# A change to a kernel

A Trainium2 kernel in raw Bass. Each change is traced through the code before it is run; then its result is given, and at the end why.

## The inputs

From the reference program:

~~~python
kernel_name = 'mk_decoder_postln_d1_seqx_r8_1fca56'
~~~

The reference program's inputs, by name, type and shape:

~~~text
x: float32 [32, 64, 512]
ctx_4096: float32 [32, 64, 512]
L0_attn_freqs_cos: float32 [1, 64]
L0_attn_freqs_sin: float32 [1, 64]
L0_attn_wq: float32 [4096, 512]
L0_attn_wk: float32 [1024, 512]
L0_attn_wv: float32 [1024, 512]
L0_attn_wo: float32 [512, 4096]
L0_attn_k_cache: float32 [128, 32, 8, 128]
L0_attn_v_cache: float32 [128, 32, 8, 128]
L0_attn_block_idx: int32 [16]
L0_xattn_Wq: float32 [512, 4096]
L0_xattn_bq: float32 [4096]
L0_xattn_Wkv: float32 [512, 2048]
L0_xattn_bkv: float32 [2048]
L0_xattn_Wo: float32 [4096, 512]
L0_xattn_bo: float32 [512]
L0_ffn_W: float32 [512, 512]
L0_ffn_b: float32 [512]
L0_ffn_A: float32 [8, 512, 16]
L0_ffn_B: float32 [8, 16, 512]
L0_ffn_p_scores: float32 [8]
~~~

## The kernel

This version passes the check below. Parts that the changes do not touch are left out, as marked.

~~~python
import concourse.bass as bass
from concourse import mybir
from contextlib import ExitStack
F32 = mybir.dt.float32
F32R = mybir.dt.float32r
I32 = mybir.dt.int32
U32 = mybir.dt.uint32
ALU = mybir.AluOpType
ACT = mybir.ActivationFunctionType
AX = mybir.AxisListType
D = 512
T = 2048
NT = T // 128
NC = D // 128
NH = 32
G = 8
HD = 128
KEYS = 576
HALF = KEYS // 2
SCALE = float(HD) ** -0.5
LN_EPS = 1e-5
E_R = 128
class Count:
    def __init__(self, h):
        self.h, self.n = h, 0
class Queue:
    def __init__(self):
        self.ops, self.seen = [], {}
    def wait(self, *tokens):
        for t in tokens:
            if t is None:
                continue
            if isinstance(t, list):
                self.wait(*t)
                continue
            c, v = t
            if self.seen.get(id(c), 0) < v:
                self.seen[id(c)] = v
                self.ops.append(lambda e, h=c.h, v=v: e.wait_ge(h, v))
    def do(self, fn, count=None, by=1):
        if count is None:
            self.ops.append(fn)
            return None
        self.ops.append(lambda e: fn(e).then_inc(count.h, by))
        count.n += by
        return (count, count.n)
    def run(self, e):
        for op in self.ops:
            op(e)
def decoder_kernel(nc, x, ctx_in, fcos, fsin, wq, wk, wv, wo, k_cache, v_cache, block_idx,
                   xWq, xbq, xWkv, xbkv, xWo, xbo, fW, fb, fA, fB, fp, out):
    with ExitStack() as top:
        pe, dve, act, pool, sp = Queue(), Queue(), Queue(), Queue(), Queue()
        def sem(name):
            return Count(top.enter_context(nc.semaphore(name)))
        def sb(name, shape, dt=F32, scope=top):
            return scope.enter_context(nc.sbuf_tensor(name, shape, dt))
        def pair(name, shape, scope=top):
            return sb(name + "h", shape, F32R, scope), sb(name + "l", shape, F32R, scope)
        def f(ap):
            return ap.bitcast(F32)
# ... lines 62 to 64 left out
        bank = [top.enter_context(nc.psum_tensor(f"bank{i}", [128, 512], F32)) for i in range(2)]
        big = [top.enter_context(nc.psum_tensor(f"big{i}", [128, 2, 512], F32)) for i in range(3)]
# ... lines 67 to 86 left out
        c_kv = sem("c_kv")
# ... lines 88 to 107 left out
        c_add = sem("c_add")
        c_ln = sem("c_ln")
        c_lna = sem("c_lna")
        c_bo = sem("c_bo")
# ... lines 112 to 115 left out
        c_ffa = sem("c_ffa")
        c_ffd = sem("c_ffd")
        c_out = sem("c_out")
        ident = sb("ident", [128, 128])
        xacc = sb("xacc", [128, NT, D])
# ... lines 121 to 125 left out
        xTh, xTl = pair("xT", [128, NC, T])
        wqh, wql = pair("wqT", [128, 4, NC, 128])
        wkvh, wkvl = pair("wkvT", [128, NC, 128])
        raw = sb("raw", [128, 3, 512])
        t_id0 = pool.do(lambda e: e.memset(ident[:, :], 0.0), c_init)
        pool.wait(t_id0)
        t_id = pool.do(lambda e: e.affine_select(
            out=ident[:, :], in_=ident[:, :], compare_op=ALU.not_equal, fill=1.0, base=0,
            pattern=[[-1, 128]], channel_multiplier=1), c_init)
        t_x = []
        def load_x(q):
            w = 1 if q == 0 else 4
            for a in range(4 * q, 4 * q + 4, w):
                t = sp.do(lambda e, a=a: e.dma_start(
                    xacc[:, a:a + w, :], xf[128 * a:128 * a + 128 * w, :].rearrange("(t p) d -> p t d", p=128)),
                    c_x[a if q == 0 else q + 3], 16)
                t_x.extend([t] * w)
        def products(dst, terms, count, first=True, final=True):
            tok = None
            for i, (a, b) in enumerate(terms):
                end = i == len(terms) - 1
                tok = pe.do(lambda e, a=a, b=b, s=first and i == 0, z=final and end:
                            e.matmul(dst, a, b, start=s, stop=z), count if end else None)
            return tok
        def split3(ah, al, bh, bl):
            return [(ah, bh), (ah, bl), (al, bh)]
        def transposes(dst, srcs, count):
            tok = None
            for i, s in enumerate(srcs):
                tok = pe.do(lambda e, i=i, s=s: e.transpose(dst[:, 128 * i:128 * i + 128], s, ident[:, :]),
                            count if i == len(srcs) - 1 else None)
            return tok
        def hi_lo(src, hi, lo, t_src, t_free, c_hi, c_lo):
            act.wait(t_src, t_free)
            a = act.do(lambda e: e.activation(hi, src, ACT.Copy), c_hi)
            dve.wait(a)
            return dve.do(lambda e: e.tensor_tensor(lo, src, f(hi), ALU.subtract), c_lo)
        t_stat = {}
        def ln_stats(tiles, t_in):
            a, b = tiles[0], tiles[-1] + 1
            dve.wait(t_in)
            for tt in tiles:
                t = dve.do(lambda e, tt=tt: e.bn_stats(stat[:, tt, :], xacc[:, tt, :]), c_ln)
            dve.wait(t)
            for tt in tiles:
                t = dve.do(lambda e, tt=tt: e.bn_aggr(mv[:, tt, :], stat[:, tt, :]), c_ln)
            dve.wait(t)
            t = dve.do(lambda e: e.tensor_scalar(mv[:, a:b, 1], mv[:, a:b, 1], LN_EPS, None, ALU.add), c_ln)
            for tt in tiles:
                t_stat[tt] = t
        t_rstd = {}
        def ln_root(tiles):
            a, b = tiles[0], tiles[-1] + 1
            act.wait([t_stat[t] for t in tiles])
            t = act.do(lambda e: e.activation(rstd[:, a:b], mv[:, a:b, 1], ACT.Sqrt), c_lna)
            for tt in tiles:
                t_rstd[tt] = t
        def ln_rows(tiles):
            a, b = tiles[0], tiles[-1] + 1
            dve.wait([t_rstd[t] for t in tiles])
            t = dve.do(lambda e: e.reciprocal(rstd[:, a:b], rstd[:, a:b]), c_ln)
            dve.wait(t)
            for tt in tiles:
                t = dve.do(lambda e, tt=tt: e.tensor_scalar(
                    xacc[:, tt, :], xacc[:, tt, :], mv[:, tt, 0:1], rstd[:, tt:tt + 1],
                    ALU.subtract, ALU.mult), c_ln)
            return t
        one = ExitStack()
# ... lines 194 to 198 left out
        v4a, v4b = sb("v4a", [128, 2, 128], F32R, one), sb("v4b", [128, 2, 128], F32R, one)
        vtmp = sb("vtmp", [64, 128], F32R, one)
        P = sb("P", [128, 8, KEYS + 64], F32, one)
        pth, ptl = pair("pt", [128, 2, 512], one)
        qTh, qTl = pair("qT", [128, 2, 512], one)
        oh, ol = pair("oT", [128, 3, 512], one)
        cosb = sb("cosb", [128, 64], F32, one)
        sinb = sb("sinb", [128, 64], F32, one)
        ccol = sb("ccol", [128, 2], F32, one)
        cs2 = sb("cs2", [128, 1], F32, one)
        bidx = sb("bidx", [128, 4], I32, one)
        prow = sb("prow", [128, 1], I32, one)
        prowf = sb("prowf", [128, 1], F32, one)
        idx0 = sb("idx0", [128, 4], F32, one)
        idx = sb("idx", [128, G, 4], I32, one)
        nmx = sb("nmx", [128, 8], F32, one)
        rsum = sb("rsum", [128, 8], F32, one)
        rrec = sb("rrec", [128, 8], F32, one)
        load_x(0)
        bi = block_idx.rearrange("(k a) -> a k", a=4)
        for a in range(4):
            t_c = sp.do(lambda e, a=a: e.dma_start(
                bidx[32 * a:32 * a + 32, :], bi[a:a + 1, :].to_broadcast([32, 4]), allow_slow_non_contiguous=True), c_cst, 16)
        sp.do(lambda e: e.dma_start(cosb[:, :], fcos.to_broadcast([128, 64])), c_cst, 16)
        sp.do(lambda e: e.dma_start(sinb[:, :], fsin.to_broadcast([128, 64])), c_cst, 16)
        for i, v in enumerate((fcos, fsin)):
            t_c = sp.do(lambda e, i=i, v=v: e.dma_start(
                ccol[:, i:i + 1], v.rearrange("a (d o) -> (a d) o", o=1).unsqueeze(1).to_broadcast([64, 2, 1]),
                allow_slow_non_contiguous=True),
                c_cst, 16)
        t_row = t_id
        for a in range(4):
            pool.wait(t_row)
            t_row = pool.do(lambda e, a=a: e.iota(prow[32 * a:32 * a + 32, :], [[0, 1]], base=0,
                                                  channel_multiplier=8), c_init)
        def constants():
            dve.wait(t_c, t_row)
            t = dve.do(lambda e: e.tensor_copy(prowf[:, :], prow[:, :]), c_kvd)
            dve.wait(t)
            t = dve.do(lambda e: e.tensor_scalar(idx0[:, :], bidx[:, :], 256.0, prowf[:, 0:1], ALU.mult, ALU.add), c_kvd)
            dve.wait(t)
            for g in range(G):
                t_idx = dve.do(lambda e, g=g: e.tensor_scalar(idx[:, g, :], idx0[:, :], float(g), None, ALU.add), c_kvd)
            t = dve.do(lambda e: e.tensor_scalar(cosb[:, :], cosb[:, :], SCALE, None, ALU.mult), c_kvd)
            t = dve.do(lambda e: e.tensor_scalar(sinb[:, :], sinb[:, :], SCALE, None, ALU.mult), c_kvd)
            t = dve.do(lambda e: e.tensor_tensor(ccol[:, :], ccol[:, :], ccol[:, :], ALU.mult), c_kvd)
            dve.wait(t)
            t = dve.do(lambda e: e.tensor_tensor(cs2[:, :], ccol[:, 0:1], ccol[:, 1:2], ALU.add), c_kvd)
            dve.wait(t)
            t_rot = dve.do(lambda e: e.tensor_scalar(cs2[:, :], cs2[:, :], SCALE, None, ALU.mult), c_kvd)
            return t_idx, t_rot
        t_v4 = t_row
        for b in range(2):
            pool.wait(t_v4)
            t_v4 = pool.do(lambda e, b=b: e.memset(f(v4b[64:128, b, :]), 0.0), c_init)
        kc_v = k_cache.rearrange("n b h d -> (n b h) d")
# ... lines 255 to 265 left out
        def raw_slot():
            s = raw_n[0] % len(raws)
            raw_n[0] += 1
            sp.wait(raw_free[s])
            return s
        def load_raw(dst_view, src):
            s = raw_slot()
            return s, sp.do(lambda e: e.dma_start(dst_view(raws[s]), src), c_raw[s], 16)
        def load_bias():
            s = raw_slot()
            sp.do(lambda e: e.dma_start(raws[s][0:32, 0:128], xbq.rearrange("(h d) -> h d", d=128)), c_raw[s], 16)
            return s, sp.do(lambda e: e.dma_start(raws[s][32:48, 0:128], xbkv.rearrange("(h d) -> h d", d=128)),
                            c_raw[s], 16)
        def as_rows(r):
            return r
        def as_blocks(r):
            return r.rearrange("p (o d) -> p o d", d=128)
        m_free = [None]
        pt_free, pt_n = [None, None], [0]
        def pt_bank():
            b = pt_n[0] % 2
            pt_n[0] += 1
            pe.wait(pt_free[b])
            return b, ps_pt[b][:, :]
        def weight(loaded, hi, lo, t_free):
            s, t_in = loaded
            b, ps = pt_bank()
            pe.wait(t_in, t_id)
            t = transposes(ps, [raws[s][:, 128 * c:128 * c + 128] for c in range(4)], c_wtr)
            raw_free[s] = t
            pt_free[b] = hi_lo(ps, hi, lo, t, t_free, c_whi, c_wlo)
            return pt_free[b]
        def split_weight(key, loaded, hi, lo, t_free, by_chunk=False, low=None):
            s, t_in = loaded
            blk = raws[s].rearrange("p (c d) -> p c d", d=128) if by_chunk else raws[s]
            act.wait(t_in, t_free)
            a = act.do(lambda e: e.activation(hi, blk, ACT.Copy), c_whi)
            eng, count = low or (pool, c_wlp)
            eng.wait(a)
            t_w[key] = raw_free[s] = eng.do(lambda e: e.tensor_tensor(lo, blk, f(hi), ALU.subtract), count)
        def token_tile(ps, t_bank_free, srcs, t_in, col, t_free):
            pe.wait(t_in, t_id, t_bank_free)
            t = transposes(ps, srcs, c_xtr)
            lo = hi_lo(ps.rearrange("p (c t) -> p c t", c=NC), xTh[:, :, col:col + 128],
                       xTl[:, :, col:col + 128], t, t_free, c_xhi, c_xlo)
            return t, lo
        CT = 1024
        t_w, w_done = {}, {}
        t_ct = [None] * NT
# ... lines 315 to 319 left out
        def flat(ap):
            return ap.rearrange("p c d -> p (c d)")
        def gather(g, what, dst, src, count, t_free):
            pool.wait(t_idx, t_free)
            for b in range(4):
                t = pool.do(lambda e, b=b: e.indirect_dma_start(
                    dst[:, b, :], None, src, bass.IndirectOffsetOnAxis(ap=idx[:, g, b:b + 1].bitcast(U32), axis=0)),
                    count, 16)
            state[what] = t
        def task(kind, n):
            if kind == "wq":
                return ("wq", n, lambda: load_raw(as_rows, wq_v[n]))
            if kind == "wo":
                return ("wo", n, lambda: load_raw(as_blocks, wo_v[n]))
            if kind == "wk":
                return ("wk", n, lambda: load_raw(as_rows, wk_v[n]))
            if kind == "wv":
                return ("wv", n, lambda: load_raw(as_rows, wv_v[n]))
            if kind == "xwq":
                return (kind, n, lambda: load_raw(as_blocks, wq2_v[n]))
            if kind == "xwk":
                return (kind, n, lambda: load_raw(as_blocks, wkv2_v[n]))
            if kind == "ctx":
                return (kind, n, lambda: load_raw(as_rows, cf[128 * n:128 * n + 128, :]))
            if kind == "bias":
                return (kind, n, load_bias)
            return (kind, n, lambda: None)
        def run_task(kind, n, loaded):
            if kind == "wq":
                t_wq[n] = weight(loaded, flat(wqh[:, n % 4]), flat(wql[:, n % 4]), wq_done.get(n - 4))
# ... lines 350 to 383 left out
            elif kind == "kn":
                b = n % 2
                w, ps = pt_bank()
                pe.wait(state["wk"], t_xT[0])
                terms = []
                for c in range(NC):
# ... lines 390 to 416 left out
            elif kind == "vs":
                b = n % 2
                act.wait(state["gv"], v_done.get(n - 2))
                a = act.do(lambda e: e.activation(vh[:, b], rkv[:, :, :], ACT.Copy), c_kva)
                pool.wait(a)
                t = pool.do(lambda e: e.tensor_tensor(vl[:, b], rkv[:, :, :], f(vh[:, b]), ALU.subtract), c_kvp)
                state["rkv_done"] = t
                t_v[n] = [t]
            elif kind == "xwq":
                split_weight(("wq", n), loaded, flat(wqh[:, n % 4]), flat(wql[:, n % 4]), wq_done[NH - 4 + n % 4])
            elif kind == "xwk":
                split_weight(("wk", n), loaded, flat(wkvh[:, :, :]), flat(wkvl[:, :, :]), state["wkv_done"])
            elif kind == "ctx":
                s, t_in = loaded
                w, ps = pt_bank()
                raw_free[s], t_ct[n] = token_tile(ps, None, [raws[s][:, 128 * c:128 * c + 128] for c in range(NC)],
                                                  t_in, CT + 128 * n, t_qp[125])
                pt_free[w] = t_ct[n]
            elif kind == "bias":
                s, t_in = loaded
                w, ps = pt_bank()
                pe.wait(t_in, t_id)
                raw_free[s] = t = pe.do(lambda e: e.transpose(ps[:, 0:48], raws[s][0:48, 0:128], ident[0:48, 0:48]),
                                        c_xtr)
                dve.wait(t)
                state["bqk"] = pt_free[w] = dve.do(lambda e: e.tensor_copy(bqk[:, :], ps[:, 0:48]), c_kvd)
            elif kind == "xt":
                w, ps = pt_bank()
                _, t_xT[n // 4] = token_tile(ps, None, [xacc[:, n, 128 * c:128 * c + 128] for c in range(NC)],
                                             t_x[n], 128 * n, None)
                pt_free[w] = t_xT[n // 4]
            elif kind == "stats":
                ts = list(range(2 * n, 2 * n + 2))
                ln_stats(ts, [t_addx[t] for t in ts])
        pre = [task(*a)[2]() for a in (("wq", 0), ("wq", 1), ("wk", 0))]
        for q in range(1, 4):
            load_x(q)
        banks = [ps_o, big[0][:, 0, :], big[0][:, 1, :], big[1][:, 0, :], big[1][:, 1, :]]
        bank_free, turn = [None] * 5, [0]
        def x_tiles(q):
            for tt in range(4 * q, 4 * q + 4):
                b = turn[0] % 5
                turn[0] += 1
                _, t_xT[q] = token_tile(banks[b], bank_free[b], [xacc[:, tt, 128 * c:128 * c + 128] for c in range(NC)],
                                        t_x[tt], 128 * tt, None)
                bank_free[b] = t_xT[q]
        x_tiles(0)
        t_idx, t_rot = constants()
        run_task("gk", 0, None)
        run_task("wq", 0, pre[0])
        run_task("wq", 1, pre[1])
        x_tiles(1)
        run_task("wk", 0, pre[2])
        plan = {}
        for g in range(G):
            s = 16 * g
            plan[s] = [("wo", 4 * g)]
            plan[s + 1] = [("wo", 4 * g + 1)]
            plan[s + 2] = [("wq", 4 * g + 2)]
            plan[s + 3] = [("wq", 4 * g + 3)]
            plan[s + 8] = [("wo", 4 * g + 2)]
            plan[s + 9] = [("wo", 4 * g + 3)]
            if g + 1 < G:
                plan[s + 4] = [("gk", g + 1), ("wk", g + 1)]
                plan[s + 5] = [("rot", g + 1), ("kn", g + 1), ("gv", g + 1)]
                plan[s + 6] = [("kT", g + 1)]
                plan[s + 7] = [("vs", g + 1)]
                plan[s + 10] = [("wv", g + 1)]
                plan[s + 11] = [("vn", g + 1)]
                plan[s + 12] = [("wq", 4 * g + 4)]
                plan[s + 13] = [("wq", 4 * g + 5)]
        for n, a in ((-1, ("xt", 12)), (-1, ("xt", 13)), (-1, ("xt", 14)), (-1, ("xt", 15)), (-1, ("vs", 0)),
                     (117, ("xwk", 0)), (118, ("xwq", 0)), (119, ("xwq", 1)), (122, ("bias", 0)),
                     (123, ("ctx", 0)), (124, ("ctx", 1)),
                     (125, ("xwq", 2)), (126, ("xwq", 3)),
                     (127, ("ctx", 2)), (128, ("ctx", 3))):
            plan.setdefault(n, []).append(a)
        order = [(s, a) for s in sorted(plan) for a in plan[s]]
        queue = [(s, task(*a)) for s, a in order]
        pending = {}
        nxt = [0]
        def prefetch(upto):
            while nxt[0] < len(queue) and queue[nxt[0]][0] <= upto:
                s, (kind, n, load) = queue[nxt[0]]
                pending[(kind, n)] = load()
                nxt[0] += 1
        UNITS = 128
        t_qp, t_q, t_s, t_max, t_exp, t_rec, t_p = {}, {}, {}, {}, {}, {}, {}
        t_phi, t_bank = {}, {}
        t_tr, t_plo, t_pv, t_olo, t_wod = {}, {}, {}, {}, {}
        t_addx = [None] * NT
        t_wop = {}
        def head(u):
            return 2 * (u // 8) + u % 2
        def qg(u):
            return (u % 8) // 2
        def q_pe(u, a=0, z=12):
            h, c0 = head(u), 512 * qg(u)
            pe.wait(t_wq[h], t_xT[qg(u)], m_free[0])
            terms = []
            for c in range(NC):
                terms += split3(wqh[:, h % 4, c, :], wql[:, h % 4, c, :],
                                xTh[:, c, c0:c0 + 512], xTl[:, c, c0:c0 + 512])
            t = products(ps_m, terms[a:z], c_q if z == 12 else None, first=a == 0, final=z == 12)
            if z == 12:
                wq_done[h] = t_qp[u] = t
        def q_out(u):
            t_q[u] = hi_lo(ps_m, qTh[:, u % 2], qTl[:, u % 2], t_qp[u], t_s.get(4 * (u - 2) + 3), c_qhi, c_qlo)
            m_free[0] = t_q[u]
        def s_pe(u, t):
            i, b = 4 * u + t, (head(u) // 4) % 2
            pe.wait(t_q[u], t_kT[head(u) // 4], t_kn[head(u) // 4], t_exp.get(i - 2))
            a, z = 128 * t, 128 * t + 128
            dst = ps_s[i % 2]
# ... lines 531 to 539 left out
        def s_max(u, t):
            i = 4 * u + t
            dve.wait(t_s[i])
            t_max[i] = dve.do(lambda e: e.tensor_reduce(
                nmx[:, i % 8:i % 8 + 1], ps_s[i % 2][:, :, 0:HALF], AX.XY, ALU.max, negate=True), c_max)
        def s_exp(u, t):
            i = 4 * u + t
            act.wait(t_max[i], t_tr.get(5 * (u - 2) + 4))
            t_exp[i] = act.do(lambda e: e.activation(
                P[:, i % 8, 0:KEYS].rearrange("p (k n) -> p k n", k=2), ps_s[i % 2][:, :, 0:HALF], ACT.Exp,
                bias=nmx[:, i % 8:i % 8 + 1], scale=1.0, accum_out=rsum[:, i % 8:i % 8 + 1]), c_exp)
        def s_norm(u, t):
            i = 4 * u + t
            dve.wait(t_exp[i])
            dve.do(lambda e: e.tensor_copy(P[:, i % 8, KEYS:KEYS + 64], P[:, i % 8, 512:KEYS]), c_dup)
            t_rec[i] = dve.do(lambda e: e.reciprocal(rrec[:, i % 8:i % 8 + 1], rsum[:, i % 8:i % 8 + 1]), c_rec)
            pool.wait((c_dup, c_dup.n), t_rec[i])
            t_p[i] = pool.do(lambda e: e.tensor_scalar(
                P[:, i % 8, :], P[:, i % 8, :], rrec[:, i % 8:i % 8 + 1], 1.0, ALU.mult, ALU.mult), c_p)
        def tr_pe(u, j):
            k = 5 * u + j
            b, ps = pt_bank()
            t_bank[k] = b
            for t in range(4):
                src = P[:, (4 * u + t) % 8, 128 * j:128 * j + 128]
                pe.wait(t_p[4 * u + t])
                t_tr[k] = pe.do(lambda e, t=t, src=src: e.transpose(ps[:, 128 * t:128 * t + 128], src, ident[:, :]),
                                c_tr if t == 3 else None)
        def tr_hi(u, j):
            k = 5 * u + j
            act.wait(t_tr[k], t_pv.get(k - 2))
            t_phi[k] = act.do(lambda e: e.activation(pth[:, k % 2], ps_pt[t_bank[k]][:, :], ACT.Copy), c_phi)
        def tr_lo(u, j):
            k = 5 * u + j
            dve.wait(t_phi[k])
            t_plo[k] = pt_free[t_bank[k]] = dve.do(lambda e: e.tensor_tensor(
                ptl[:, k % 2], ps_pt[t_bank[k]][:, :], f(pth[:, k % 2]), ALU.subtract), c_plo)
# ... lines 577 to 589 left out
        def o_out(u):
            t_olo[u] = hi_lo(ps_o, oh[:, u % 3], ol[:, u % 3], t_pv[5 * u + 4], t_wod.get(u - 3), c_ohi, c_olo)
        def m_bank(u, t):
            return ps_s[0][:, 0, :] if u == UNITS - 1 and t % 2 else ps_m
        def wo_pe(u, t):
            a, z, tt = 128 * t, 128 * t + 128, 4 * qg(u) + t
            pe.wait(t_olo[u], t_wo[head(u - 1)], t_wo[head(u)], m_free[0] if m_bank(u, t) is ps_m else t_exp[4 * u + 3],
                    t_addx[tt - 2] if u == UNITS - 1 and t >= 2 else None)
            terms = []
            for w in (u - 1, u):
                h = head(w)
                terms += split3(oh[:, w % 3, a:z], ol[:, w % 3, a:z], woh[:, h % 3], wol[:, h % 3])
            tok = products(m_bank(u, t), terms, c_wo)
            for w in (u - 1, u):
                t_wod[w] = tok
                wo_done[head(w)] = tok
            t_wop[tt] = tok
        def wo_add(u, t):
            tt = 4 * qg(u) + t
            dve.wait(t_wop[tt], t_addx[tt])
            t_addx[tt] = dve.do(lambda e: e.tensor_tensor(
                xacc[:, tt, :], m_bank(u, t), xacc[:, tt, :], ALU.add), c_add)
            if m_bank(u, t) is ps_m:
                m_free[0] = t_addx[tt]
        def wo_steps(u):
            w, half = (u - 1, 0) if u % 2 == 0 else (u - 2, 1)
            return [(w, 2 * half), (w, 2 * half + 1)] if 1 <= w < UNITS else []
        def real(u):
            return 0 <= u < UNITS
        q_pe(0)
        q_out(0)
        run_task("kn", 0, None)
        run_task("rot", 0, None)
        q_pe(1)
        run_task("kT", 0, None)
        run_task("gv", 0, None)
        run_task("wv", 0, task("wv", 0)[2]())
        x_tiles(2)
        run_task("vn", 0, None)
        pe.wait(bank_free)
        prefetch(1)
        on_pe = ("wq", "wo", "wk", "wv", "kn", "vn", "kT", "ctx", "xt")
        for u in range(-1, UNITS + 2):
            nxt_, cur, todo = real(u + 1), real(u), wo_steps(u)
            prefetch(u + 2)
            def new(fn, t):
                if nxt_:
                    fn(u + 1, t)
            def old(fn, j):
                if cur:
                    fn(u, j)
            def wo_do(fn, i):
                if todo:
                    fn(*todo[i])
            new(s_pe, 0)
            if real(u + 2):
                q_out(u + 2)
            old(tr_hi, 1)
            new(s_max, 0)
            old(tr_lo, 1)
            new(s_exp, 0)
            old(pv_pe, 0)
            wo_do(wo_pe, 0)
            new(s_norm, 0)
            old(tr_pe, 2)
            wo_do(wo_add, 0)
            new(s_pe, 1)
            old(tr_hi, 2)
            new(s_max, 1)
            old(tr_lo, 2)
            new(s_exp, 1)
            old(pv_pe, 1)
            old(tr_pe, 3)
# ... lines 663 to 699 left out
        def barrier(engines):
            toks = [(c, c.n) for c in counts if c.n]
            for e in engines:
                e.wait(toks)
# ... lines 704 to 709 left out
        HT = NT // 2
# ... lines 711 to 729 left out
        GG = 2 * G
        STEPS = 4 * GG
        def blocks_at(g, s):
            if s == 0:
                return [("wo", 4 * g + j) for j in range(4)]
            if g == GG - 1:
                return {1: [("fw", 0), ("fw", 1)], 2: [("fw", 2), ("fw", 3), ("fa", 0), ("fb", 0)]}.get(s, [])
            if s == 1:
                a = [("wk", g + 2)] if g + 2 < GG else []
                return a + ([("wv", g + 2), ("wv", g + 3)] if g % 2 == 0 and g + 2 < GG else [])
            if s == 2:
                return [("wq", 4 * (g + 1) + j) for j in range(4)]
            return []
        def tiles_at(g, s):
            return [HT + 2 * s, HT + 2 * s + 1] if g == G - 1 else []
        line = [("wv", 0), ("wv", 1)] + [("ctx", t) for t in range(4, HT)] + [("wk", 1)]
        for n in range(STEPS):
            line += [("ctx", t) for t in tiles_at(n // 4, n % 4)] + blocks_at(n // 4, n % 4)
# ... lines 748 to 765 left out
        def ahead(upto):
            while at[0] < min(len(line), upto):
                fetched[line[at[0]]] = load2(*line[at[0]])
                at[0] += 1
        def take(kind, n):
            assert line[at[1]] == (kind, n), (line[at[1]], kind, n)
            ahead(at[1] + len(raws))
            at[1] += 1
            return fetched.pop((kind, n))
        def load_fa():
            r = raw_slot()
            for c in range(NC):
                t = sp.do(lambda e, c=c: e.dma_start(
                    raws[r][:, 128 * c:128 * c + 128].rearrange("p (x r) -> p x r", r=16),
                    fA[:, 128 * c:128 * c + 128, :].rearrange("x p r -> p x r")), c_raw[r], 16)
            return r, t
        def wk_at(g):
            return (wkh2[:, :], wkl2[:, :]) if g % 2 else (flat(wkvh[:, :, :]), flat(wkvl[:, :, :]))
        FA = CT + 512
# ... lines 785 to 812 left out
        q_banks = ps_q + [ps_tp, ps_w, ps_sc[:, 0, :], ps_sc[:, 1, :]] + ps_ov
        ov_free = [None, None]
        def q_bank():
            b = q_turn[0] % q_ring[0]
            q_turn[0] += 1
            pe.wait(q_free[b])
            return b, q_banks[b]
        def tile_bank(tt, over):
            if over:
                pe.wait(ov_free[tt % 2])
                return ov_free, tt % 2, ps_ov[tt % 2]
            b, ps = q_bank()
            return q_free, b, ps
        t_x2 = [None] * NT
        x2_done, ct_done = [None] * 4, [None] * 4
        def ctx_tile(tt, over=False):
            s, t_in = take("ctx", tt)
            i = tt % HT
            free, b, ps = tile_bank(tt, over)
            raw_free[s], t_ct[tt] = token_tile(ps, None, [raws[s][:, 128 * c:128 * c + 128] for c in range(NC)], t_in,
                                               CT + 128 * i, ct_done[i // 2])
            free[b] = t_ct[tt]
        def x2_tile(tt, t_in, over=False):
            i = tt % HT
            free, b, ps = tile_bank(tt, over)
            t, t_x2[tt] = token_tile(ps, None, [xacc[:, tt, 128 * c:128 * c + 128] for c in range(NC)], t_in,
                                     128 * i, x2_done[i // 2])
            free[b] = t_x2[tt]
            pool.wait(t, t_bob)
            t_addx[tt] = pool.do(lambda e: e.tensor_tensor(xacc[:, tt, :], xacc[:, tt, :], bob[:, :], ALU.add), c_bo)
        t_x3, t_x3t, t_l3 = [None] * NT, [None] * NT, [None] * NT
        def normal3(tiles):
            ln_stats(tiles, [t_addx[t] for t in tiles])
            ln_root(tiles)
            t = ln_rows(tiles)
            for tt in tiles:
                t_l3[tt] = t
        def x3_tile(tt, t_free, over=False):
            free, b, ps = tile_bank(tt, over)
            t_x3t[tt], t_x3[tt] = token_tile(ps, None, [xacc[:, tt, 128 * c:128 * c + 128] for c in range(NC)],
                                             t_l3[tt], 128 * (tt % 8), t_free)
            free[b] = t_x3[tt]
        def rows2(g, s):
            return [HT * (g // G) + 2 * s, HT * (g // G) + 2 * s + 1]
        t_q2, t_k2, t_v2, t_s2, t_p2, t_pt2, t_pv2, t_o2 = {}, {}, {}, {}, {}, {}, {}, {}
        t_wo2, t_tr2 = {}, {}
        w_free = [None]
        def qproj(n, p):
            g, s = n // 4, n % 4
            c0 = 256 * s
            b, ps = q_bank()
            pe.wait([t_x2[t] for t in rows2(g, s)])
            for j in range(2):
                h = 4 * g + 2 * p + j
                pe.wait(t_w[("wq", h)])
                terms = []
                for c in range(NC):
                    terms += split3(wqh[:, h % 4, c], wql[:, h % 4, c], xTh[:, c, c0:c0 + 256], xTl[:, c, c0:c0 + 256])
                t = products(ps[:, 256 * j:256 * j + 256], terms, c_q)
                w_done[("wq", h)] = t
            x2_done[s] = t
            views = []
            act.wait(t, t_s2.get(n - 1), t_bqk)
            for j in range(2):
                h = (4 * g + 2 * p + j) % NH
                hi, lo = q2h[:, :, p, 64 * j:64 * j + 64], q2l[:, :, p, 64 * j:64 * j + 64]
                src = ps[:, 256 * j:256 * j + 256].rearrange("p (b i) -> p b i", i=64)
                views.append((hi, lo, src, bqk[:, h:h + 1]))
                a = act.do(lambda e, hi=hi, src=src, h=h: e.activation(
                    hi, src, ACT.Identity, bias=bqk[:, h:h + 1]), c_qhi)
            dve.wait(a)
            for hi, lo, src, bq in views:
                t = dve.do(lambda e, hi=hi, lo=lo, src=src, bq=bq: e.scalar_tensor_tensor(
                    lo, src, bq, f(hi), ALU.add, ALU.subtract), c_qlo)
            q_free[b] = t_q2[n] = t
        def kproj(g, s):
            c0 = CT + 256 * s
            wh, wl = wk_at(g)
            b, ps = q_bank()
            pe.wait(t_w[("wk", g)], [t_ct[t] for t in rows2(g, s)])
            terms = []
            for c in range(NC):
                w = slice(128 * c, 128 * c + 128)
                terms += split3(wh[:, w], wl[:, w], xTh[:, c, c0:c0 + 256], xTl[:, c, c0:c0 + 256])
            t = products(ps[:, 0:256], terms, c_kv)
            w_done[("wk", g)] = t
            ct_done[s] = t
            src = ps[:, 0:256].rearrange("p (b i) -> p b i", i=64)
            hi, lo = k2[:, 4 * s:4 * s + 4, 0, :], k2[:, 4 * s:4 * s + 4, 1, :]
            bk = bqk[:, 32 + g % G:33 + g % G]
            act.wait(t, t_s2.get(4 * (g - 1) + s), t_bqk)
            a = act.do(lambda e: e.activation(hi, src, ACT.Identity, bias=bk), c_kva)
            dve.wait(a)
            q_free[b] = t_k2[(g, s)] = dve.do(lambda e: e.scalar_tensor_tensor(
                lo, src, bk, f(hi), ALU.add, ALU.subtract), c_kvd)
        def vproj(g, s):
            b, ps = q_bank()
            pe.wait(t_w[("wv", g)], t_w[("wv", g + 1)], [t_ct[t] for t in rows2(g, s)])
            for i in range(2):
                a0 = CT + 256 * s + 128 * i
                terms = []
                for c in range(NC):
                    terms += split3(xTh[:, c, a0:a0 + 128], xTl[:, c, a0:a0 + 128], flat(wvh2[:, c]), flat(wvl2[:, c]))
                t = products(ps[:, 256 * i:256 * i + 256], terms, c_kv)
            w_done[("wv", g)] = w_done[("wv", g + 1)] = t
            ct_done[s] = t
# ... lines 919 to 921 left out
        def scores2(n):
            g, s = n // 4, n % 4
            pe.wait(t_q2[n], t_k2[(g, s)], t_p2.get(("add", n - 1)))
            tok = []
            for bp in range(2):
# ... lines 927 to 934 left out
            for bp in range(2):
                ab = ps_sc[:, bp, :].rearrange("p (x a k) -> p x a k", a=2, k=64)
                low = sB[:, bp].rearrange("p (x k) -> p x k", k=64)
                dst = P2[:, bp].rearrange("p (x k) -> p x k", k=64)
                act.wait(tok[bp], t_p2.get(("add", n - 1)))
                a = act.do(lambda e, low=low, ab=ab: e.activation(low, ab[:, :, 1, :], ACT.Copy), c_sub)
                dve.wait(a, t_tr2.get(n - 1))
# ... lines 942 to 952 left out
        def softmax2(n):
            pv = flat(P2[:, :, :]).rearrange("p (x k) -> p x k", k=64)
            dve.wait(t_p2[("exp", n)])
            a = dve.do(lambda e: e.tensor_reduce(sm2[:, :], pv, AX.X, ALU.add), c_sum)
            dve.wait(a)
            a = dve.do(lambda e: e.reciprocal(sm2[:, :], sm2[:, :]), c_rec)
            pool.wait(a)
            t_p2[n] = pool.do(lambda e: e.tensor_tensor(
                pv, pv, sm2[:, :].unsqueeze(2).to_broadcast([128, 8, 64]), ALU.mult), c_p)
        def turn2(n):
            pe.wait(t_p2[n], t_pt2.get(n - 1))
            t_tr2[n] = transposes(ps_tp, [flat(P2[:, :, :])[:, 128 * b:128 * b + 128] for b in range(4)], c_tr)
            t_pt2[n] = hi_lo(ps_tp, p2h[:, :], p2l[:, :], t_tr2[n], t_pv2.get(n - 1), c_phi, c_plo)
# ... lines 966 to 985 left out
        def wo2(n, i):
# ... lines 987 to 996 left out
            for j in range(4):
                pe.wait(t_w[("wo", 4 * g + j)])
                t = products(ps, split3(o2h[:, 4 * i + j], o2l[:, 4 * i + j], uh[:, j], ul[:, j]),
                             c_wo if j == 3 else None, first=j == 0, final=j == 3)
            for j in range(4):
                w_done[("wo", 4 * g + j)] = t
            t_wo2[n] = t
            dve.wait(t, t_addx[tt])
            free[b] = t_addx[tt] = dve.do(lambda e: e.tensor_tensor(
                xacc[:, tt, :], ps, xacc[:, tt, :], ALU.add), c_add)
        ps_u = bank[0][:, :]
        def low_rank_pe(q, t_free):
            c0 = 512 * (q % 2)
            pe.wait([t_x3[t] for t in range(4 * q, 4 * q + 4)], t_w[("fa", 0)], t_free, t_pt2[STEPS - 1])
            terms = []
            for c in range(NC):
                terms += split3(xTh[:, c, FA:FA + 128], xTl[:, c, FA:FA + 128],
                                xTh[:, c, c0:c0 + 512], xTl[:, c, c0:c0 + 512])
            return products(ps_u, terms, c_ff)
# ... lines 1016 to 1033 left out
        def rows(tiles):
            t = ln_rows(tiles)
            for tt in tiles:
                t_ln[tt] = t
# ... lines 1038 to 1048 left out
        for tt in (0, 1):
# ... lines 1050 to 1056 left out
        for tt in (2, 3):
# ... lines 1058 to 1062 left out
        for tt in (4, 5):
# ... lines 1064 to 1068 left out
        for n in range(STEPS):
# ... lines 1070 to 1109 left out
            if g + 1 < GG:
                kproj(g + 1, s)
                if g % 2 == 1:
                    vproj(g + 1, s)
            if not early and not last:
                for a in work[2:]:
                    weight2(*a)
            if n < 4:
                ts = [HT + 2 * n, HT + 2 * n + 1]
                ln_stats(ts, [t_addx[t] for t in ts])
                ln_root(ts)
                rows(ts)
            if g == G + 1:
                normal3(rows2(0, s))
        t_ur = low_rank_pe(0, None)
        x3_tile(4, x2_done[2])
        wo2(STEPS - 1, 0)
        wo2(STEPS - 1, 1)
        pe.wait(t_p2[("add", STEPS - 1)], ov_free, w_free)
        barrier((dve, act, pool, sp))
        two.close()
        three = ExitStack()
        fbb = sb("fbb", [128, 512], F32, three)
        uTh, uTl = pair("uT", [128, 512], three)
        z = sb("z", [128, 2, 512], F32, three)
        junk = sb("junk", [128, 2, 512], F32, three)
        nrm = sb("nrm", [128, NT, 2], F32, three)
        nz = sb("nz", [128, NT, 2], F32, three)
        gam = sb("gam", [128, NT], F32, three)
        t_fbb = sp.do(lambda e: e.dma_start(fbb[:, :], fb.rearrange("(a d) -> a d", a=1).to_broadcast([128, 512])),
                      c_fbb, 16)
        ps_z = [big[1][:, 0, :], big[1][:, 1, :]]
        ps_mm = [big[2][:, 0, :], big[2][:, 1, :], bank[1][:, :]]
        z_free, mm_free, zs_free = [None, None], [None] * 3, [None, None]
        t_u, u_free, uslot = {}, None, None
        t_zz, t_nz, t_res, x3_done = {}, {}, {}, {}
        def low_rank_out(t):
            act.wait(t, uslot, t_pcol)
            a = act.do(lambda e: e.activation(uTh[:, :], ps_u, ACT.Identity, scale=pcol[:, 0:1]), c_ffa)
            dve.wait(a)
            return dve.do(lambda e: e.scalar_tensor_tensor(
                uTl[:, :], ps_u, pcol[:, 0:1], f(uTh[:, :]), ALU.mult, ALU.subtract), c_ffd)
        def z_pe(tt):
            b, s = tt % 2, slice(128 * (tt % 8), 128 * (tt % 8) + 128)
            pe.wait(z_free[b], t_x3[tt], [t_w[("fw", o)] for o in range(4)])
            terms = []
            for c in range(NC):
                terms += split3(xTh[:, c, s], xTl[:, c, s], xTh[:, c, CT:CT + 512], xTl[:, c, CT:CT + 512])
            x3_done[tt] = products(ps_z[b], terms, c_ff)
        def z_out(tt):
            b = tt % 2
            dve.wait(x3_done[tt], zs_free[b], t_fbb)
            z_free[b] = t_zz[tt] = dve.do(lambda e: e.tensor_tensor(z[:, b, :], ps_z[b], fbb[:, :], ALU.add), c_ffd)
            pool.wait(t_zz[tt], t_x3t[tt])
            t_res[tt] = pool.do(lambda e: e.tensor_tensor(
                xacc[:, tt, :], xacc[:, tt, :], z[:, b, :], ALU.add), c_bo)
        def m_pe(tt):
            mb, us = tt % 3, slice(128 * (tt % 4), 128 * (tt % 4) + 128)
            pe.wait(t_u[tt // 4], mm_free[mb], t_w[("fb", 0)])
            return products(ps_mm[mb], split3(uTh[:, us], uTl[:, us], flat(wkvh[:, :, :]), flat(wkvl[:, :, :])), c_ff)
        def norms(tt, t):
            b, mb = tt % 2, tt % 3
            act.wait(t_zz[tt], t_nz.get(tt - 1))
            act.do(lambda e: e.activation(junk[:, 0, :], z[:, b, :], ACT.Square, accum_out=nrm[:, tt, 0:1]), c_ffa)
            act.wait(t)
            a = act.do(lambda e: e.activation(junk[:, 1, :], ps_mm[mb], ACT.Square, accum_out=nrm[:, tt, 1:2]), c_ffa)
            act.wait(a)
            t_nz[tt] = act.do(lambda e: e.activation(nz[:, tt, :], nrm[:, tt, :], ACT.Sqrt), c_ffa)
            zs_free[b] = [t_nz[tt], t_res[tt]]
        def mix(tt):
            mb = tt % 3
            n0, n1, gm = nz[:, tt, 0:1], nz[:, tt, 1:2], gam[:, tt:tt + 1]
            dve.wait(t_nz[tt])
            d = dve.do(lambda e: e.tensor_scalar(n1, n1, 1e-6, None, ALU.add), c_ffd)
            yield
            dve.wait(d)
            d = dve.do(lambda e: e.reciprocal(n1, n1), c_ffd)
            yield
            dve.wait(d)
            d = dve.do(lambda e: e.scalar_tensor_tensor(gm, n0, 0.5, n1, ALU.mult, ALU.mult), c_ffd)
            yield
            dve.wait(d)
            d = dve.do(lambda e: e.tensor_scalar(gm, gm, 1.0, None, ALU.min), c_ffd)
            yield
            dve.wait(d, t_res[tt])
            mm_free[mb] = t_addx[tt] = dve.do(lambda e: e.scalar_tensor_tensor(
                xacc[:, tt, :], ps_mm[mb], gm, xacc[:, tt, :], ALU.mult, ALU.add), c_add)
        def measure(tiles):
            a, b = tiles[0], tiles[-1] + 1
            dve.wait([t_addx[t] for t in tiles])
            for tt in tiles:
                t = dve.do(lambda e, tt=tt: e.bn_stats(stat[:, tt, :], xacc[:, tt, :]), c_ln)
                yield
            dve.wait(t)
            for tt in tiles:
                t = dve.do(lambda e, tt=tt: e.bn_aggr(mv[:, tt, :], stat[:, tt, :]), c_ln)
            yield
            dve.wait(t)
            t = dve.do(lambda e: e.tensor_scalar(mv[:, a:b, 1], mv[:, a:b, 1], LN_EPS, None, ALU.add), c_ln)
            for tt in tiles:
                t_stat[tt] = t
            ln_root(tiles)
        def finish(tiles):
            a, b = tiles[0], tiles[-1] + 1
            dve.wait([t_rstd[t] for t in tiles])
# ... lines 1215 to 1217 left out
            for tt in tiles:
                t = dve.do(lambda e, tt=tt: e.tensor_scalar(
                    xacc[:, tt, :], xacc[:, tt, :], mv[:, tt, 0:1], rstd[:, tt:tt + 1],
                    ALU.subtract, ALU.mult), c_ln)
                yield
            sp.wait(t)
            t_out.append(sp.do(lambda e: e.dma_start(
                of[128 * a:128 * b, :].rearrange("(t p) d -> p t d", p=128), xacc[:, a:b, :]), c_out, 16))
        def in_turn(*parts):
            parts = list(parts)
            while parts:
                for p in list(parts):
                    try:
                        next(p)
                    except StopIteration:
                        parts.remove(p)
        t_out = []
        u_free = t_u[0] = low_rank_out(t_ur)
        for tt in range(NT):
# ... lines 1237 to 1263 left out
        def _(e):
            sp.run(e)
        @block.gpsimd
        def _(e):
            pool.run(e)
        @block.scalar
        def _(e):
            act.run(e)
        @block.vector
        def _(e):
            dve.run(e)
        @block.tensor
        def _(e):
            pe.run(e)
_INS = ['x', 'ctx_4096', 'L0_attn_freqs_cos', 'L0_attn_freqs_sin', 'L0_attn_wq', 'L0_attn_wk', 'L0_attn_wv',
# ... lines 1279 to 1281 left out
def kernel(**inputs):
# ... lines 1283 to 1287 left out
    for name in _INS:
        a = np.ascontiguousarray(inputs[name])
        arrays[f"in_{name}"] = a
        args.append(nc.dram_tensor(f"in_{name}", a.shape, mybir.dt.from_np(a.dtype), kind="ExternalInput").ap())
    o = nc.dram_tensor("out_0", (32, 64, 512), F32, kind="ExternalOutput").ap()
# ... lines 1293 to 1296 left out
~~~

## The check

Each version is built for the chip and then run in the instruction-level simulator with its race detector on. The run must end, and the outputs must be finite and agree with the reference within bounds. A version can fail by a data race, a semaphore race, a deadlock, NaN or inf, wrong values, a read of memory that it has not written, or a refusal by the build. The simulator fills memory that was never written with NaN and refuses most reads of bytes that still belong to an earlier tile. The race detector takes semaphore waits and drains, with what follows from them, as order. Queue order serves between TensorE's matmuls and transposes, except in the row-tile case below; on another engine it does not order a compute instruction's write after an earlier compute instruction's read, whatever the distance. It also counts as data races, when nothing orders them, two engines on one PSUM bank and 32-partition quadrant, reads included; two matmuls from different row tiles of one tiling mode into one bank and quadrant; and two Pool instructions in which different Q7 cores both read or both write the same 16 partitions, the cores being counted from each operand's start partition. A wait on an engine's compute instruction covers its earlier compute instructions. Most reads of SBUF or PSUM bytes last written under another tensor's name are refused, padding included.

## Change 1, to the kernel above

~~~diff
--- before.py
+++ after.py
@@ -214,7 +214,6 @@
         nmx = sb("nmx", [128, 8], F32, one)
         rsum = sb("rsum", [128, 8], F32, one)
         rrec = sb("rrec", [128, 8], F32, one)
-        load_x(0)
         bi = block_idx.rearrange("(k a) -> a k", a=4)
         for a in range(4):
             t_c = sp.do(lambda e, a=a: e.dma_start(
@@ -448,7 +447,8 @@
             elif kind == "stats":
                 ts = list(range(2 * n, 2 * n + 2))
                 ln_stats(ts, [t_addx[t] for t in ts])
-        pre = [task(*a)[2]() for a in (("wq", 0), ("wq", 1), ("wk", 0))]
+        load_x(0)
+        pre = [task(*a)[2]() for a in (("wq", 0), ("wk", 0), ("wq", 1))]
         for q in range(1, 4):
             load_x(q)
         banks = [ps_o, big[0][:, 0, :], big[0][:, 1, :], big[1][:, 0, :], big[1][:, 1, :]]
@@ -460,13 +460,11 @@
                 _, t_xT[q] = token_tile(banks[b], bank_free[b], [xacc[:, tt, 128 * c:128 * c + 128] for c in range(NC)],
                                         t_x[tt], 128 * tt, None)
                 bank_free[b] = t_xT[q]
-        x_tiles(0)
         t_idx, t_rot = constants()
         run_task("gk", 0, None)
+        x_tiles(0)
         run_task("wq", 0, pre[0])
-        run_task("wq", 1, pre[1])
-        x_tiles(1)
-        run_task("wk", 0, pre[2])
+        run_task("wk", 0, pre[1])
         plan = {}
         for g in range(G):
             s = 16 * g
@@ -485,11 +483,12 @@
                 plan[s + 11] = [("vn", g + 1)]
                 plan[s + 12] = [("wq", 4 * g + 4)]
                 plan[s + 13] = [("wq", 4 * g + 5)]
-        for n, a in ((-1, ("xt", 12)), (-1, ("xt", 13)), (-1, ("xt", 14)), (-1, ("xt", 15)), (-1, ("vs", 0)),
+        for n, a in ((-1, ("xt", 8)), (-1, ("xt", 9)), (-1, ("xt", 10)), (-1, ("xt", 11)), (-1, ("vs", 0)),
+                     (0, ("xt", 12)), (1, ("xt", 13)), (1, ("xt", 14)), (2, ("xt", 15)),
                      (117, ("xwk", 0)), (118, ("xwq", 0)), (119, ("xwq", 1)), (122, ("bias", 0)),
                      (123, ("ctx", 0)), (124, ("ctx", 1)),
-                     (125, ("xwq", 2)), (126, ("xwq", 3)),
-                     (127, ("ctx", 2)), (128, ("ctx", 3))):
+                     (125, ("ctx", 2)), (126, ("ctx", 3)),
+                     (127, ("xwq", 2)), (128, ("xwq", 3))):
             plan.setdefault(n, []).append(a)
         order = [(s, a) for s in sorted(plan) for a in plan[s]]
         queue = [(s, task(*a)) for s, a in order]
@@ -617,17 +616,26 @@
         def real(u):
             return 0 <= u < UNITS
         q_pe(0)
+        run_task("kn", 0, None)
         q_out(0)
-        run_task("kn", 0, None)
+        run_task("wq", 1, pre[2])
         run_task("rot", 0, None)
         q_pe(1)
+        x_tiles(1)
         run_task("kT", 0, None)
         run_task("gv", 0, None)
         run_task("wv", 0, task("wv", 0)[2]())
-        x_tiles(2)
         run_task("vn", 0, None)
         pe.wait(bank_free)
         prefetch(1)
+        t_first = {}
+        def first_keys(s):
+            ps, c0 = big[s][:, 1 - s, :], CT + 256 * s
+            pe.wait(t_exp[4 * UNITS - 1], t_w[("wk", 0)], t_ct[2 * s], t_ct[2 * s + 1])
+            terms = []
+            for c in range(NC):
+                terms += split3(wkvh[:, c, :], wkvl[:, c, :], xTh[:, c, c0:c0 + 256], xTl[:, c, c0:c0 + 256])
+            t_first[s] = products(ps[:, 0:256], terms, c_kv)
         on_pe = ("wq", "wo", "wk", "wv", "kn", "vn", "kT", "ctx", "xt")
         for u in range(-1, UNITS + 2):
             nxt_, cur, todo = real(u + 1), real(u), wo_steps(u)
@@ -641,6 +649,8 @@
             def wo_do(fn, i):
                 if todo:
                     fn(*todo[i])
+            if u >= UNITS - 1 and u - UNITS + 1 < 2:
+                first_keys(u - UNITS + 1)
             new(s_pe, 0)
             if real(u + 2):
                 q_out(u + 2)
@@ -888,13 +898,17 @@
         def kproj(g, s):
             c0 = CT + 256 * s
             wh, wl = wk_at(g)
-            b, ps = q_bank()
-            pe.wait(t_w[("wk", g)], [t_ct[t] for t in rows2(g, s)])
-            terms = []
-            for c in range(NC):
-                w = slice(128 * c, 128 * c + 128)
-                terms += split3(wh[:, w], wl[:, w], xTh[:, c, c0:c0 + 256], xTl[:, c, c0:c0 + 256])
-            t = products(ps[:, 0:256], terms, c_kv)
+            if g == 0 and s in t_first:
+                b, t = (1, 4)[s], t_first[s]
+                ps = q_banks[b]
+            else:
+                b, ps = q_bank()
+                pe.wait(t_w[("wk", g)], [t_ct[t] for t in rows2(g, s)])
+                terms = []
+                for c in range(NC):
+                    w = slice(128 * c, 128 * c + 128)
+                    terms += split3(wh[:, w], wl[:, w], xTh[:, c, c0:c0 + 256], xTl[:, c, c0:c0 + 256])
+                t = products(ps[:, 0:256], terms, c_kv)
             w_done[("wk", g)] = t
             ct_done[s] = t
             src = ps[:, 0:256].rearrange("p (b i) -> p b i", i=64)
@@ -1133,6 +1147,7 @@
         uTh, uTl = pair("uT", [128, 512], three)
         z = sb("z", [128, 2, 512], F32, three)
         junk = sb("junk", [128, 2, 512], F32, three)
+        gm_m = sb("gm_m", [128, 2, 512], F32, three)
         nrm = sb("nrm", [128, NT, 2], F32, three)
         nz = sb("nz", [128, NT, 2], F32, three)
         gam = sb("gam", [128, NT], F32, three)
@@ -1191,9 +1206,17 @@
             dve.wait(d)
             d = dve.do(lambda e: e.tensor_scalar(gm, gm, 1.0, None, ALU.min), c_ffd)
             yield
-            dve.wait(d, t_res[tt])
-            mm_free[mb] = t_addx[tt] = dve.do(lambda e: e.scalar_tensor_tensor(
-                xacc[:, tt, :], ps_mm[mb], gm, xacc[:, tt, :], ALU.mult, ALU.add), c_add)
+            if tt >= NT - 3:
+                dve.wait(d, t_res[tt])
+                mm_free[mb] = t_addx[tt] = dve.do(lambda e: e.scalar_tensor_tensor(
+                    xacc[:, tt, :], ps_mm[mb], gm, xacc[:, tt, :], ALU.mult, ALU.add), c_add)
+                return
+            b = tt % 2
+            act.wait(d, t_addx[tt - 2] if tt >= 2 else None)
+            mm_free[mb] = a = act.do(lambda e: e.activation(gm_m[:, b, :], ps_mm[mb], ACT.Copy, scale=gm), c_ffa)
+            pool.wait(a)
+            t_addx[tt] = pool.do(lambda e: e.tensor_tensor(
+                xacc[:, tt, :], xacc[:, tt, :], gm_m[:, b, :], ALU.add), c_bo)
         def measure(tiles):
             a, b = tiles[0], tiles[-1] + 1
             dve.wait([t_addx[t] for t in tiles])
~~~

### Trace

1. The hunks in order.
   - Start-up: `load_x(0)` moves after the constant DMAs. The `pre` order becomes wq0, wk0, wq1. `x_tiles(0)` follows `gk`.
   - Plan: xt 8..11 go to step -1, xt 12..15 to steps 0, 1, 1, 2. ctx 2, 3 go to 125, 126 and xwq 2, 3 to 127, 128.
   - Before the loop: `kn` precedes `q_out(0)`, wq 1 runs later, and `x_tiles(1)` replaces `x_tiles(2)`. `first_keys` is new and writes `big[0][:, 1, :]` and `big[1][:, 0, :]` on c_kv. The loop calls it at u = 127 and 128.
   - `kproj` takes those products as q_banks 1 and 4.
   - `gm_m` is new, 4096 bytes per partition in scope `three`.
   - `mix`: for tt < 13 the DVE multiply-add becomes an ACT scale into `gm_m` and a Pool add.

2. Can a moved wait name a token that does not exist yet? `t_x` is still filled in the order q = 0..3, so `t_x[8]` is tile 8. wq 1 is recorded before `q_pe(1)`, which needs `t_wq[1]`. wk 0 is recorded before `kn`, which waits on `state["wk"]`. `m_free[0]` is set in `q_out(0)` before `q_pe(1)`. Every wait names a token already recorded and each queue runs in recorded order, so no cycle can form from the printed lines.

3. Is xT written before it is read? `q_pe(u)` waits on `t_xT[qg(u)]`. The first iteration, u = -1, calls `q_out(1)`, so `q_pe(u + 3)` is issued about one iteration ahead. Unit 2 needs group 1, recorded before the loop. Unit 4 needs group 2, finished by xt 11 at step -1, while `q_pe(4)` falls near iteration 1. Unit 6 needs group 3, finished by xt 15 at step 2, and `q_pe(6)` falls near iteration 3. The order holds.

4. Start-up banks: `x_tiles(0)` takes `banks` 0..3 and `x_tiles(1)` takes 4, 0, 1, 2, each after `pe.wait(t_in, t_id, t_bank_free)`. `pe.wait(bank_free)` then stands before the first scores. This closes.

5. Transposes share two pt banks, and `pt_free` for a unit's bank is set only in `tr_lo`. Steps 0, 1 and 2 now hold two, three and two tasks in `on_pe`. If they ran between a `tr_pe` and its `tr_lo`, the second could take the bank still to be read. Their place in the loop is in left-out lines, so no fault is established here.

6. Is the bank of `first_keys` free? It waits on `t_exp[511]`, the last exponential. That wait covers the earlier ACT reads, and each exponential follows its own maximum through `act.wait(t_max[i], ...)`. The last output projection writes `ps_s[0][:, 0, :]` for odd t. If `ps_s` is big[0] and big[1], as their use as start-up banks suggests, `first_keys` takes the other half of big[0] and a half of big[1].

7. Operands of `first_keys`: ctx 0, 1 are recorded at 123, 124, before u = 127. ctx 2, 3 come at 125, 126, before u = 128. Both write columns 1024..1535, after `t_qp[125]`, the last reader of that q group. xwk at step 117 fills `wkvh` and `wkvl`, and `t_w[("wk", 0)]` is waited on. These reads are ordered.

8. Are q_banks 1 and 4 the same memory? `ps_u = bank[0]` waits on `t_pt2`, and `ps_z` on big[1] waits on the scores' adds. That fits `ps_tp` as bank[0] and `ps_sc` as big[1], so index 4 would be `big[1][:, 0, :]` and index 1 the second half of big[0]. Could another `q_bank()` take bank 1 before `kproj(0, 0)` reads it? The turn order at the start of phase two is left out, so this stays a risk only.

9. xwq 2, 3 at 127 and 128 wait on `wq_done[30]` and `wq_done[31]`, which units 126 and 127 have set by then. This closes as far as printed.

10. `mix`, buffer side: ACT writes `gm_m[:, b, :]` after `t_addx[tt - 2]`, the Pool read of the same half. Pool reads it after `a`. `gm_m` is thus written under its own name first. The ACT read of `ps_mm` with a [128, 1] scale is legal, since the Trainium skill's ScalarE page allows a per-partition pointer scale. `mm_free[mb] = a` also covers the earlier ACT Square of that bank. The next matmul there is ordered.

11. `mix`, residual side. The old line was `dve.wait(d, t_res[tt])`. The new branch keeps only `act.wait(d, t_addx[tt - 2] ...)` and `pool.wait(a)`. `t_res[tt]` is a Pool instruction that reads and writes `xacc[:, tt, :]`, and the new Pool add reads and writes the same bytes. The Trainium skill's GPSIMD page states that completion gates what waits on the semaphore and does not hold back the next Pool instruction. The check likewise does not let Pool's queue order stand for a compute instruction's write after an earlier compute instruction's read.

12. Does another chain carry `t_res[tt]`? For tt = 0 there is no `t_addx[-2]`. `d` follows `t_nz[0]`, which follows `t_zz[0]`, and `t_zz[0]` precedes `t_res[0]` without waiting for it. The one printed carrier is `zs_free[0] = [t_nz[0], t_res[0]]`, taken by `z_out(2)` on DVE. It helps only if `z_out(2)` is recorded before the Pool add of `mix(0)`. For tt = 7 the carriers are `z_out(9)`, `t_addx[5]` if `z_out(7)` was recorded before `mix(5)`, or a `measure` that waits on `t_addx[6]`. For tt = 13..15 the old wait remains. The loop that decides is left out.

13. Space: 4 KiB is added in `three`, opened after `two.close()`. Growth is small.

14. Weighing: a wait on `t_res[tt]` is removed for thirteen tiles. No printed line restores it, and tile 0 depends on a single accidental chain. The pt banks and the phase-two bank turns are weaker unseen risks. The forecast is two Pool accesses to `xacc` left unordered, a data race, with real doubt because an early `z_out` would close it.

Verdict before the run: it fails with a data race (chance of passing: 48 in 100).

### Result

The version failed with a data race.

~~~text
RaceCondition: Single-core race (core 0)
READ(xacc) without proper synchronization with prior op WRITE(xacc) which is Pool instruction #808, but this READ is only synchronized with Pool instructions through #807.
Prior Instruction I-2994 :  PL TensorTensor wait:S[c_ffd]>=2 out=[dt.float32@xacc_set:[[8192, 128], [1, 512]]] in=[dt.float32@xacc_set:[[8192, 128], [1, 512]], dt.float32@z_set:[[1024, 128], [1, 512]]] op=AluOpType.add  update:S[c_bo]++1
Current Instruction I-2998 :  PL TensorTensor wait:S[c_ffa]>=8 out=[dt.float32@xacc_set:[[8192, 128], [1, 512]]] in=[dt.float32@xacc_set:[[8192, 128], [1, 512]], dt.float32@gm_m_set:[[1024, 128], [1, 512]]] op=AluOpType.add  update:S[c_bo]++1
~~~

## Trying a fix

Steps 11 and 12 found this fault. Pool instruction #808 (I-2994) is the `z` add whose token is `t_res[tt]`; I-2998 is the new `gm_m` add on `xacc`. Its `c_ffa` wait comes from `pool.wait(a)` and covers Pool only through #807. The Pool wait must name `t_res[tt]`.

~~~diff
--- before.py
+++ after.py
@@ -1215,5 +1215,5 @@
             act.wait(d, t_addx[tt - 2] if tt >= 2 else None)
             mm_free[mb] = a = act.do(lambda e: e.activation(gm_m[:, b, :], ps_mm[mb], ACT.Copy, scale=gm), c_ffa)
-            pool.wait(a)
+            pool.wait(a, t_res[tt])
             t_addx[tt] = pool.do(lambda e: e.tensor_tensor(
                 xacc[:, tt, :], xacc[:, tt, :], gm_m[:, b, :], ALU.add), c_bo)
~~~

Pool now waits on `c_bo` for `t_res[tt]`, recorded by `z_out(tt)` earlier in the same queue, so its read and write of `xacc` follow the `z` add and no cycle arises. No space is added. The remaining risk is a second fault hidden by the first: later `xacc` readers wait on `t_addx`, but the left-out loop, the pt banks of step 5 and the bank turn of step 8 stay unseen. Chance of passing: 82 in 100.

The patched version passed the check.

The pass confirms that the wait on `t_res[tt]` was enough; the patched version was not run on a chip. It cures the missing order within Pool and keeps the ACT and Pool split; Pool now holds the second add until the first on the same tile of `xacc` is done. Adding `t_res[tt]` to `act.wait(d, ...)` would also serve, but would hold ACT's scale back. No other hunk of change 1 was tested alone.

## Why change 1 failed

The rule is the check's: order comes from semaphore waits and drains, with what follows from them. Queue order serves between TensorE instructions, except across row tiles; on Pool it did not order this read after the earlier write. Before the change, `dve.wait(d, t_res[tt])` stood between the two accesses, with the second one on DVE.

On a chip, both adds use all 128 partitions from the same start, so each Q7 core reads only the partitions it wrote itself. The Trainium skill's GPSIMD page states a stale read for partitions that a different core wrote, and has a core start N+1 after its share of N; whether a core's own posted write is always visible to its next read stays open here. Harm is unclear; not run.

The trace in hindsight. The forecast was right, and by the real cause; the deciding steps 11 and 12 hold.



Step 12 left the deciding order of `z_out` and `mix` open because that loop is left out; the message settles that no chain covered the reported pair. Steps 5 and 8 rested on left-out lines, and step 6 on a guess at `ps_s`. The patched version, differing only in this wait, passed, so the check found no fault in those doubts.

To carry over. When an instruction moves from one engine to another and its wait list is rewritten, check each dropped token against the new instruction's operands, even where the dropped producer sits on the new instruction's own queue, as with Pool here. A chain of waits through another engine that covers the producer will also do.
